# A change to a kernel

A Trainium2 kernel in raw Bass. Each change is traced through the code before it is run; then its result is given, and at the end why.

## The inputs

From the reference program:

~~~python
kernel_name = 'mk_gnn_resnorm_d4_gnn_r8_03eb74'
~~~

The reference program's inputs, by name, type and shape:

~~~text
x: float32 [1250, 1024]
src: int32 [21250]
dst: int32 [21250]
edge_type_8: int32 [21250]
L0_gnn_W: float32 [1024, 1024]
L0_gnn_b: float32 [1024]
L1_gnn_W_self0: float32 [1024, 1024]
L1_gnn_W_neigh0: float32 [1024, 1024]
L1_gnn_b0: float32 [1024]
L1_gnn_W_self1: float32 [1024, 1024]
L1_gnn_W_neigh1: float32 [1024, 1024]
L1_gnn_b1: float32 [1024]
L2_gnn_rms_w: float32 [1024]
L2_gnn_W_down: float32 [1024, 256]
L2_gnn_Wl: float32 [256, 256]
L2_gnn_Wr: float32 [256, 256]
L2_gnn_att: float32 [4, 64]
L2_gnn_W_up: float32 [256, 1024]
L3_gnn_weight: float32 [8, 1024, 1024]
L3_gnn_root: float32 [1024, 1024]
L3_gnn_bias: float32 [1024]
L3_gnn_w_gate: float32 [2048, 1024]
L3_gnn_b_gate: float32 [1024]
~~~

## The kernel

This version passes the check below. Parts that the changes do not touch are left out, as marked.

~~~python
from contextlib import ExitStack
import concourse.bass as bass
from concourse import mybir
F32 = mybir.dt.float32
F32R = mybir.dt.float32r
F16 = mybir.dt.float16
I32 = mybir.dt.int32
ALU = mybir.AluOpType
ACT = mybir.ActivationFunctionType
AX = mybir.AxisListType
N = 1250
D = 1024
# ... lines 13 to 49 left out
        self.h, self.step, self.n, self.at, self.total = h, step, 0, {}, 0
    def tick(self, *key):
        self.n += self.step
        self.at[key] = self.n
        return self.h, self.step
# ... lines 55 to 72 left out
    def at(self, *key):
        return self.tiles[self.of.get(key, 0)]
# ... lines 75 to 95 left out
def program(nc, x, xt, src, dst, ety, w0, b0, ws0, wn0, bb0, ws1, wn1, bb1, rmsw, wdown, wl, wr, att, wup, wupt,
            wrel, wslab, root, bias, wgate, bgate, out):
    ctx = ExitStack()
    with ctx:
        def at(name, shape, dt, kb):
            return nc.alloc_sbuf_tensor_at(name, shape, dt, offset=BASE + int(kb * KB))
# ... lines 102 to 118 left out
        XD = dram("XD", (2, 128, NT, D), F16)
# ... lines 120 to 129 left out
        P, V, A, G = steps("tensor_done"), steps("vector_done"), steps("scalar_done"), steps("gpsimd_done")
# ... lines 131 to 143 left out
        xw_out, ww_out = [landed(f"xw_out{i}") for i in range(3)], [landed(f"ww_out{i}") for i in range(2)]
        slab_w, u_out = [landed(f"slab_w{i}") for i in range(6)], [landed(f"u_out{i}") for i in range(NU)]
        u_in, v_in, xd_out, xd_in = [landed(f"u_in{i}") for i in range(4)], landed("v_in"), landed("xd_out"), landed("xd_in")
        xd_first = landed("xd_first")
        rows_in, em_put = [landed(f"rows_in{i}") for i in range(2)], landed("em_put")
        em_in, bd_in = [landed(f"em_in{i}") for i in range(2)], [landed(f"bd_in{i}") for i in range(2)]
        wu_in, x2_in, bg_in, acc_in = landed("wu_in"), landed("x2_in"), landed("bg_in"), landed("acc_in")
        ws_in, gd_out, gd_in = [landed(f"ws_in{i}") for i in range(6)], landed("gd_out"), landed("gd_in")
        tr_in, w3_in = [landed(f"tr_in{i}") for i in range(NA)], [landed(f"w3_in{i}") for i in range(3)]
        xs_in, out_put = [landed(f"xs_in{i}") for i in range(3)], [landed(f"out_put{i}") for i in range(8)]
        psum = Banks([ctx.enter_context(nc.psum_tensor(f"ps{i}", [128, 512], F32)) for i in range(8)], P.h)
        ident = at("ident", [128, 128], F32, 0)
        lmask = at("lmask", [128, 128], F32, 0.5)
        neg = at("neg", [128, 250], F32, 2)
        zero_w = at("zero_w", [128, N], F32, 200.46875)
        bc = at("bc", [128, D], F32, 3)
        ei = at("ei", [EP, 3, ET], I32, 7)
        cnt = at("cnt", [EP, 2, ET], F32, 9)
        adr = at("adr", [EP, 2, ET], I32, 10.375)
        ef = at("ef", [EP, 3, ET], F32, 11.75)
        key = at("key", [EP, 2, ET], F32, 13.75)
        dup = at("dup", [EP, 2, ET], F32, 15.125)
        tt = [at(f"tt{i}", [128, 256], F32, 11.75 + i) for i in range(5)]
        trash_i = at("trash_i", [128, 2], I32, 17.5)
        trash = at("trash", [128, 2], F32, 17.53125)
        onesf = at("onesf", [128, 2], F32, 17.59375)
        rw = at("rw", [128, 8], F32, 17.625)
        brel = at("brel", [128, 8], F32, 17.65625)
        bg = at("bg", [128, 8], F32, 17.6875)
        ident16 = at("ident16", [128, 128], F16, 17.71875)
        deg = at("deg", [128, 10], F32, 17.96875)
        dis = at("dis", [128, 10], F32, 18.03125)
        dinv = at("dinv", [128, 10], F32, 18.09375)
        rms = at("rms", [128, 10], F32, 18.15625)
        t10 = at("t10", [128, 10], F32, 18.21875)
        mvb = at("mvb", [128, NT, 2], F32, 18.28125)
        rsd = at("rsd", [128, NT], F32, 18.375)
        vpe = at("vpe", [128, NT], F32, 18.4375)
        nmr = at("nmr", [128, NT], F32, 18.5)
        stb = at("stb", [128, NT, 4, 6], F32, 18.5625)
        onesb = at("onesb", [128, 128], F32R, 18.5625)
        O = 19.5
        eqj = at("eqj", [EP, 8, EP], F16, O + 186.25)
        wt = at("wt", [128, 8, D], F32, O + 40)
        upt = at("upt", [128, 8, 256], F32, O + 137)
        ups = at("ups", [128, 2, 8, 256], F32R, O + 145)
        vf = [at(f"vf{i}", [128, 512], F32, O + 161 + 2 * i) for i in range(3)]
        wmean = at("wmean", [128, 256], F32, O + 167)
        rf = [at(f"rf{i}", [128, 512], F32, O + 168 + 2 * i) for i in range(6)]
        sf = [at(f"sf{i}", [128, 2, 512], F32R, O + 112 + 4 * i) for i in range(6)]
        xin = at("xin", [128, 8, N], F32, O + 72)
        yraw = at("yraw", [128, NT, D], F32, O)
        bp = at("bp", [128, NT, N], F32R, O + 137)
        slab = [at(f"slab{i}", [128, N], F32, O + 111.5 + 5 * i) for i in range(5)]
        dgj = at("dgj", [128, 2, 128], F32, O + 120)
        dgp = at("dgp", [128, 2, NT], F32, O + 121)
        yhi = at("yhi", [128, NT, D], F32R, O + 40)
        ylo = at("ylo", [128, NT, D], F32R, O + 80)
        xT = at("xT", [128, 8, N], F32, O)
        xtl = at("xtl", [128, 8, N], F32R, O)
        xth = at("xth", [128, 8, N], F32R, O + 39.25)
        am = at("am", [128, NT, N], F32R, O + 78.5)
        zt = [at(f"zt{i}", [128, D], F32, kb) for i, kb in enumerate((3, 11.75, O + 128, O + 132))]
        hhi = at("hhi", [128, NT, 256], F32R, O + 127.5)
        hlo = at("hlo", [128, NT, 256], F32R, O + 137.5)
        wb = [at(f"wb{i}", [128, 2, 8, 256], F32R, O + 147.5 + 16 * i) for i in range(2)]
        wp = [at(f"wp{i}", [128, 8, 128], F32, O + 179.5 + 4 * i) for i in range(2)]
        lt = [at(f"lt{i}", [128, D], F32, O + 163.5 + 4 * i) for i in range(NL)]
        zl = [at(f"zl{i}", [128, D], F32, kb) for i, kb in enumerate(
            (11.75, O + 147.5, O + 151.5, O + 155.5, O + 159.5, O + 179.5, O + 183.5))]
        t3 = [at("t31", [128, 256], F32, 1), at("t32", [128, 256], F32, 2), tt[4]]
        wd = at("wd", [128, 8, 256], F32, O + 127.5)
        wlr = at("wlr", [128, 2, 2, 256], F32, O + 135.5)
        xd = at("xd", [128, 2, N], F32, O + 94.5)
        wds = at("wds", [128, 2, 8, 256], F32R, O + 78.5)
        xlx = at("xlx", [128, NT, 4, 65], F32, O + 150)
        xrn = at("xrn", [128, NT, 256], F32, O + 160.25)
        atb = at("atb", [128, 256], F32, O + 171)
        zg = at("zg", [128, NT, 256], F32, O + 139.5)
        ed = at("ed", [128, NT, 4], F32, O + 187.5)
        wraw2 = [at(f"wraw2{i}", [128, 8, 128], F32, O + 172.25 + 4 * i) for i in range(3)]
        whl2 = [at(f"whl2{i}", [128, 2, 8, 128], F32R, O + 78.5 + 8 * i) for i in range(3)]
        wus = at("wus", [128, 2, 8, 256], F32R, O + 111.5)
        ones = at("ones", [128, 128], F32, 0.5)
        xw_t = [at(f"xw_t{i}", [128, 418], F32, 1 + 1.65625 * i) for i in range(3)]
        wa_t = at("wa_t", [128, 256], F32, 6)
        wb_t = [at(f"wb_t{i}", [128, 2, 2, 128], F32R, 11.75 + 2 * i) for i in range(2)]
        sw = [at(f"sw{i}", [128, 512], F32, O + 172.25 + 2 * ((i + 2) % 6)) for i in range(6)]
        sl = [at(f"sl{i}", [128, 2, 512], F32R, kb) for i, kb in enumerate(
            [O + v for v in (103.5, 107.5, 160.25, 164.25, 86.5, 90.5, 94.5, 98.5, 78.5, 82.5)] + [11.75])]
        ue = [at(f"ue{i}", [128, 512], F32, kb) for i, kb in enumerate((1, 3, 5, O + 168.25))]
        wmx = at("wmx", [128, 16 * NBR], F32, 17)
        rsx = at("rsx", [128, NBR, NT], F32, 17.25)
        sc = at("sc", [128, NBR], F32, 17.40625)
        smx = at("smx", [128, NBR + 1], F32, 17.4375)
        gl = [at(f"gl{i}", [EP, NB, 256], F32, O + 129 + 5 * i) for i in range(2)]
        gr = [at(f"gr{i}", [EP, NB, 256], F32, O + 139 + 5 * i) for i in range(2)]
        ee = at("ee", [EP, ET, 4], F32, O + 184.5)
        eb = [at(f"eb{i}", [128, N, 4], F32, O + 19.75 * i) for i in range(2)]
        pb = [at(f"pb{i}", [128, N], F32, O + 40 + 4.90625 * i) for i in range(6)]
        pt = [at(f"pt{i}", [128, 4, 128], F32, O + 128 + 2 * i) for i in range(NPT)]
        gn = at("gn", [128, NT, 256], F32, O + 160.25)
        gT = at("gT", [128, 2, N], F32, O + 170.25)
        wu = at("wu", [128, 2, D], F32, O + 180.25)
        mx = at("mx", [128, 2, 4], F32, O + 69.5)
        rd = at("rd", [128, 2, 4], F32, O + 69.5625)
        nb = [at(f"nb{i}", [128, N], F32, 1 + 5 * i) for i in range(2)]
        z3 = [at(f"z3{i}", [128, D], F32, O + 4 * i) for i in range(NT)]
        back, mid = (O + 40, O) if NBR % 2 == 0 else (O, O + 40)
        mh = at("mh", [128, 8, 640], F32R, mid)
        ml = at("ml", [128, 8, 640], F32R, mid + 20)
        xhb = at("xhb", [128, NT, D], F16, back)
        xob = at("xob", [128, NT, D], F16, back + 20)
        x3p = [[at(f"x3p{i}{t}", [128, D], F16, (O + 4 * (i - 1) if i else 13) + 2 * t) for t in range(2)] for i in range(NT)]
        a16 = [at(f"a16{i}", [128, NT, 640], F16, O + 80 + 12.5 * i) for i in range(2)]
        acc = at("acc", [128, 8, N], F32, O + 121)
        wraw = [at(f"wraw{i}", [128, 8, 128], F32, O + 160.25 + 4 * i) for i in range(3)]
        whl = [at(f"whl{i}", [128, 2, 8, 128], F32R, O + (105, 113, 172.25)[i]) for i in range(3)]
        ar = [at(f"ar{i}", [128, 640], F32, 1 + 2.5 * i) for i in range(NA)]
        tmp = [at(f"tmp{i}", [128, 384], F32, 8.5 + 1.5 * i) for i in range(3)]
        ib = at("ib", [128, 640], F32, O + 180.25)
        rsb = at("rsb", [128, N], F32, O + 182.75)
        gs = at("gs", [128, 2, 2, 640], F32R, O + 93)
        gsh = at("gsh", [128, 2, N], F32R, O + 160.25)
        gsl = at("gsl", [128, 2, N], F32R, O + 170.25)
        ws = [at(f"ws{i}", [128, 2, 2, 128], F32R, O + 93 + 2 * i) for i in range(6)]
        vv = at("vv", [128, 2, 2, D], F32R, O + 105)
        uu = [at(f"uu{i}", [128, NT, 2, 512], F32, O + 40 - 40 * i) for i in range(2)]
        yy = [at(f"yy{i}", [128, NT, 2, 2, 512], F16, O + 40 - 40 * i) for i in range(2)]
        ty = [at(f"ty{i}", [128, 512], F32, 13 + 2 * i) for i in range(2)]
        ones_h = at("ones_h", [128, 128], F16, O + 187.75)
        graw = at("graw", [128, 2, 640], F32, O + 88)
        on = [at(f"on{i}", [128, D], F32, O + 80 + 4 * i) for i in range(2)]
        on_end = [at(f"on_end{i}", [128, D], F32, mid + 4 * i) for i in range(5)]
        zz = [at(f"zz{i}", [128, 384], F32, 13 + 1.5 * i) for i in range(3)]
        xs = [at(f"xs{i}", [128, 640], F32, 1 + 2.5 * i) for i in range(3)]
        gw = [at(f"wt{i}", [128, 2, 2, 128], F32R, O + (103, 180.25)[i]) for i in range(2)]
        sage_weights = ((wn0, ws0), (wn1, ws1))
        diag = EM.rearrange("a (b h) -> (a b) h", h=4)
        heads = [(i, h) for i in range(NT) for h in range(4)]
        tiles2 = [t[o] for t in (root, wgate[1]) for o in range(8)]
        tiles3 = [wrel[rel, o] for h, rel in HALVES[BH:] for o in range(8)] + [wgate[0][o] for _ in range(2) for o in range(8)]
        TILES = [[[5 * h, 5 * h + 1, 5 * h + 2], [5 * h + 3, 5 * h + 4]] for h in range(2)]
        def groups_of(k0):
            return list(range(4 * k0, min(4 * k0 + 4, NT)))
        def four(ps, r):
            return ps[:, :].rearrange("p (m c) -> p m c", m=4)[:, :, 0:r]
        def tensor(pe):
            w = Waits(pe)
            psum.start()
            def sum_of(ap, pairs):
                for q, (l, r) in enumerate(pairs):
                    i = pe.matmul(ap, l, r, start=(q == 0), stop=(q == len(pairs) - 1))
                return i
            def turn(ps, blocks):
                for o, i, q in blocks:
                    ins = pe.transpose(o, i, q)
                return ins
            def equal_keys(n, ts):
                ps = psum.take("eq", n, ts[0], n=5)
                w.wait_ge(*V("key"))
                w.wait_ge(*G("const"))
                w.wait_ge(*psum.empty("eq", n, ts[0]))
                for m, t in enumerate(ts):
                    i = pe.matmul(ps[0:EP, EP * m:EP * m + EP], key[:, n, t:t + 1].broadcast_to([EP, EP]),
                                  ident[0:EP, 0:EP], start=True, stop=True)
                i.then_inc(*P.tick("eq", n, ts[0]))
            def project(n):
                i, j = n // 2, n % 2
                r, c = ROWS[i], slice(512 * j, 512 * j + 512)
                ps = psum.take("y", n, n=5)
                w.wait_ge(*paced[0]("w0"))
                w.wait_ge(*paced[1]("w0"))
                w.wait_ge(*psum.empty("y", n))
                sum_of(ps[0:r, :], [(xin[:, k, 128 * i:128 * i + r], wt[:, k, c]) for k in range(8)]).then_inc(*P.tick("y", n))
            def fold(q):
                g, k = q // 8, q % 8
                w.wait_ge(*V("sf", q))
                for m in range(2):
                    c = slice(128 * m, 128 * m + 128)
                    if k == 0:
                        ps = psum.take("fold", g, m, b=5 + (2 * g + m) % 3)
                        w.wait_ge(*psum.empty("fold", g, m))
                    ps, t = psum.at("fold", g, m), sf[q % 6]
                    pe.matmul(ps[:, :], ups[:, 0, k, c], t[:, 0, :], start=(k == 0), stop=False)
                    pe.matmul(ps[:, :], ups[:, 0, k, c], t[:, 1, :], start=False, stop=False)
                    i = pe.matmul(ps[:, :], ups[:, 1, k, c], t[:, 0, :], start=False, stop=(k == 7))
                    if k == 7:
                        i.then_inc(*P.tick("fold", g, m))
                    elif m == 1:
                        i.then_inc(*P.tick("sf", q))
                if k == 7:
                    P.at["sf", q] = P.n
            for ts, _ in DUP0:
                equal_keys(0, ts)
            ps = psum.take("wmean", n=5)
            w.wait_ge(*up_in("up"))
            w.wait_ge(*psum.empty("wmean"))
            sum_of(ps[:, 0:256], [(onesf[:, 0:1].broadcast_to([128, 128]), upt[:, k, :]) for k in range(8)]).then_inc(*P.tick("wmean"))
            more = iter(DUP1)
            for n in range(20):
                project(n)
                for ts, _ in [g for _, g in zip(range(3), more)]:
                    equal_keys(1, ts)
                for q in FOLD[n]:
                    fold(q)
            rs = [psum.take("rowsum", c, b=5 + c) for c in range(3)]
            for k in range(NT):
                r = ROWS[k]
                if k == 0:
                    for c in range(3):
                        w.wait_ge(*psum.empty("rowsum", c))
                w.wait_ge(*V("onesb"))
                w.wait_ge(*V("bp", k))
# ... lines 358 to 596 left out
            def count(n, h, av):
                for c, (o0, cn) in enumerate(HC[h]):
                    ps = psum.take("cnt", n, c)
                    w.wait_ge(*V("ones_h"))
                    w.wait_ge(*psum.empty("cnt", n, c))
                    sum_of(ps[:, 0:cn], [(ones_h[0:ROWS[k], :], av[0:ROWS[k], k, o0:o0 + cn])
# ... lines 603 to 691 left out
        def vector(dve):
# ... lines 693 to 930 left out
                    turned_rows("hT", 0)
                for q in range(4):
                    for i in range(NT):
                        r = ROWS[i]
                        if q == 0 and i + 1 < NT:
                            if layer == 0:
                                split_x1(i + 1)
                            else:
                                turned_rows("hT", i + 1)
                        w.wait_ge(*A("hhi", layer, q, i))
                        t = psum.taken_out(V, "hn", layer, q, i)
                        dve.tensor_tensor(hlo[0:r, i, :], psum.at("hn", layer, q, i)[0:r, 0:256],
                                          hhi[0:r, i, :].bitcast(F32), ALU.subtract).then_inc(*t)
                        if q == 0 and i == 8:
                            low_weights(layer, 1, 0)
                    V.at["hlo", layer, q] = V.n
                    for i in range(NT):
                        if layer == 0:
                            finish_inner(q, i)
                        else:
                            finish_outer(q, i)
                        if i == 3 and q < 3:
                            low_weights(layer, 0, q + 1)
                    if q < 3:
                        low_weights(layer, 1, q + 1)
            for i in range(NT):
                turned_rows("x2T", i)
                if i == 3:
                    w.wait_ge(*wd_in("atb"))
                    w.wait_ge(*P("so", 1, 3, 9))
                    dve.tensor_tensor(wd[:, :, :], wd[:, :, :], rw[:, :, None].broadcast_to([128, 8, 256]),
                                      ALU.mult).then_inc(*V.tick("wd"))
                    w.wait_ge(*A("wds"))
                    dve.tensor_tensor(wds[:, 1, :, :], wd[:, :, :], wds[:, 0, :, :].bitcast(F32),
                                      ALU.subtract).then_inc(*V.tick("wds"))
            w.wait_ge(*V.now())
            dve.tensor_tensor(t10[:, :], rsd[:, :], rsd[:, :], ALU.mult).then_inc(*V.tick())
            w.wait_ge(*V.now())
            dve.tensor_tensor(t10[:, :], t10[:, :], mvb[:, :, 1], ALU.mult).then_inc(*V.tick())
            w.wait_ge(*V.now())
            dve.tensor_scalar(out=vpe[:, :], in0=t10[:, :], scalar1=RMS_EPS, scalar2=None, op0=ALU.add).then_inc(*V.tick("rmsv"))
            rsqrt(dve, w, rms[:, :], vpe[:, :], t10[:, :], "rms")
            w.wait_ge(*V.now())
            w.wait_ge(*P("x2T", 9, 1))
            for s in x2_out:
                w.wait_ge(*s("last"))
            dve.memset(xlx[:, :, :, 64:65], 1.0).then_inc(*V.tick())
            def low2(n):
                w.wait_ge(*A("w2", n))
                dve.tensor_tensor(whl2[n % 3][:, 1, :, :], wraw2[n % 3][:, :, :], whl2[n % 3][:, 0, :, :].bitcast(F32),
                                  ALU.subtract).then_inc(*V.tick("w2", n))
            low2(0)
            low2(1)
            for i in range(NT):
                r, ps = ROWS[i], psum.at("xlr", i)
                w.wait_ge(*P("xlr", i))
                dve.tensor_scalar(out=xlx[0:r, i, :, 0:64], in0=ps[0:r, 0:256].rearrange("p (h d) -> p h d", h=4),
                                  scalar1=rms[0:r, i:i + 1], scalar2=None, op0=ALU.mult).then_inc(*V.tick())
                t = psum.taken_out(V, "xlr", i)
                V.at["xlr", i] = V.n
                dve.tensor_scalar(out=xrn[0:r, i, :], in0=ps[0:r, 256:512], scalar1=rms[0:r, i:i + 1], scalar2=None,
                                  op0=ALU.mult).then_inc(*t)
            w.wait_ge(*A("xd"))
            for i0, i1 in ((0, 5), (5, 9), (9, 10)):
                r, m = ROWS[i0], i1 - i0
                zf = zg[0:r, i0:i1, :].rearrange("p m f -> p (m f)")
                w.wait_ge(*V.now())
                for i in range(i0, i1):
                    dve.tensor_tensor(zg[0:r, i, :].rearrange("p (h d) -> p h d", h=4), xlx[0:r, i, :, 0:64],
                                      xrn[0:r, i, :].rearrange("p (h d) -> p h d", h=4), ALU.add).then_inc(*V.tick())
                w.wait_ge(*V.now())
                dve.scalar_tensor_tensor(out=zf, in0=zf, scalar=0.2, in1=zf, op0=ALU.mult, op1=ALU.max).then_inc(*V.tick())
                w.wait_ge(*V.now())
                dve.tensor_tensor(zg[0:r, i0:i1, :], zg[0:r, i0:i1, :], atb[0:r, None, :].broadcast_to([r, m, 256]),
                                  ALU.mult).then_inc(*V.tick())
                w.wait_ge(*V.now())
                t = V.tick("ed")
                for i in range(i0, i1):
                    V.at["ed", i] = V.n
                dve.tensor_reduce(out=ed[0:r, i0:i1, :].rearrange("p m h -> p (m h)"),
# ... lines 1011 to 1017 stand in the diff
                pv, a = psum.at("wat", n)[:, 0:256].rearrange("p (g c) -> p g c", g=2), n % 2
                w.wait_ge(*A("wb_t", n))
                dve.tensor_tensor(wb_t[a][:, 1, :, :], pv, wb_t[a][:, 0, :, :].bitcast(F32), ALU.subtract).then_inc(
                    *psum.taken_out(V, "wat", n))
                V.at["wb_t", n] = V.n
            def low_slab(q):
                t = sl[q % NS]
                w.wait_ge(*A("slab", q))
                dve.tensor_tensor(t[:, 1, :], sw[q % 6][:, :], t[:, 0, :].bitcast(F32), ALU.subtract).then_inc(*V.tick("slab", q))
                dve.tensor_reduce(out=wmx[:, q:q + 1], in_=sw[q % 6][:, :], axis=AX.X, op=ALU.max,
                                  apply_absolute_value=True).then_inc(*V.tick("wmx", q))
            for b, t0 in enumerate(range(0, ET, NB)):
                a, m = b % 2, min(NB, ET - t0)
                zl_, zr_, to = gl[a][:, 0:m, :], gr[a][:, 0:m, :], ee[:, t0:t0 + m, :].rearrange("p m h -> p (m h)")
                w.wait_ge(*rows_in[a](b))
                dve.tensor_tensor(zl_, zl_, zr_, ALU.add).then_inc(*V.tick())
                w.wait_ge(*V.now())
                dve.scalar_tensor_tensor(out=zr_.rearrange("p m f -> p (m f)"), in0=zl_.rearrange("p m f -> p (m f)"),
                                         scalar=0.2, in1=zl_.rearrange("p m f -> p (m f)"), op0=ALU.mult,
                                         op1=ALU.max).then_inc(*V.tick())
                w.wait_ge(*V.now())
                dve.tensor_tensor(zl_, zr_, atb[0:EP, None, :].broadcast_to([EP, m, 256]), ALU.mult).then_inc(*V.tick())
                w.wait_ge(*V.now())
                dve.tensor_reduce(out=to, in_=zl_.rearrange("p m (h d) -> p (m h) d", h=4), axis=AX.X,
                                  op=ALU.add).then_inc(*V.tick("ee", b))
                for n in range(16):
                    if SPLIT_WA[n] == b:
                        beside(n)
                    if SPLIT2[n] == b and n >= 3:
                        low2(n)
                for q in range(16 * NBR):
                    if SPLIT_SLAB[q] == b:
                        low_slab(q)
            w.wait_ge(*V.now())
            dve.tensor_reduce(out=smx[:, 0:NBR], in_=wmx[:, :].rearrange("p (r q) -> p r q", r=NBR), axis=AX.X,
                              op=ALU.max).then_inc(*V.tick("smx"))
            V.at["s8",] = V.n
            def maxima(i, h):
                r, a = ROWS[i], i % 2
                w.wait_ge(*em_in[a](i))
                if i >= 2:
                    w.wait_ge(*A("exp", i - 2, 3))
                dve.tensor_reduce(out=mx[0:r, a, h:h + 1], in_=eb[a][0:r, :, h], axis=AX.X, op=ALU.max,
                                  negate=True).then_inc(*V.tick("mx", i, h))
            def weigh_late(i):
                r, a, n = ROWS[i], i % 2, (4 * i + 3) % 6
                w.wait_ge(*A("exp", i, 3))
                w.wait_ge(*bd_in[a](i))
                dve.tensor_tensor(pb[n][0:r, :], pb[n][0:r, :], nb[a][0:r, :], ALU.mult).then_inc(*V.tick("weighed", i, 3))
            def normalise(i):
                r, a = ROWS[i], i % 2
                pv = psum.at("att", i)[0:r, 0:260].rearrange("p (h c) -> p h c", h=4)
                w.wait_ge(*P("att", i, 3))
                dve.tensor_scalar(out=rd[0:r, a, :], in0=pv[:, :, 64], scalar1=1e-16, scalar2=None, op0=ALU.add).then_inc(*V.tick())
                w.wait_ge(*V.now())
                dve.reciprocal(rd[0:r, a, :], rd[0:r, a, :]).then_inc(*V.tick())
                w.wait_ge(*V.now())
                t = psum.taken_out(V, "att", i)
                V.at["gn", i] = V.n
                dve.tensor_tensor(gn[0:r, i, :].rearrange("p (h d) -> p h d", h=4), pv[:, :, 0:64],
                                  rd[0:r, a, :, None].broadcast_to([r, 4, 64]), ALU.mult).then_inc(*t)
            w.wait_ge(*P("wat", 15))
            for s in (xl_out, ed_out, *xw_out, *ww_out):
                w.wait_ge(*s("last"))
            for h in range(4):
                maxima(0, h)
            for g, (i, h) in enumerate(heads):
                r = ROWS[i]
                n = (3 * g + 2) % NPT
                ps = psum.at("pt", i, h, 2)
                w.wait_ge(*P("pt", i, h, 2))
                if 3 * g + 2 >= NPT:
                    w.wait_ge(*P("att", *heads[(3 * g + 2 - NPT) // 3]))
                dve.tensor_copy(pt[n][0:128, 0:1, 0:r], four(ps, r)[0:128, 0:1]).then_inc(*V.tick())
                t = psum.taken_out(V, "pt", i, h, 2)
                V.at["pt", i, h] = V.n
                dve.tensor_copy(pt[n][0:98, 1:2, 0:r], four(ps, r)[0:98, 1:2]).then_inc(*t)
                if h == 1:
                    weigh_late(i)
                if i + 1 < NT:
                    maxima(i + 1, h)
                if h == 2 and i > 0:
                    normalise(i - 1)
            normalise(9)
            V.at["s9",] = V.n
            w.wait_ge(*P("s9"))
            w.wait_ge(*A("s9"))
            w.wait_ge(*A("gT", 9))
            for s in em_in:
                w.wait_ge(*s("last"))
            w.wait_ge(*wu_in("wu"))
            def rest_x3(tiles):
                for q in tiles:
                    r = ROWS[q]
                    w.wait_ge(*A("xh", q))
                    dve.scalar_tensor_tensor(out=x3p[q][1][0:r, :], in0=z3[q][0:r, :], scalar=XS, in1=x3p[q][0][0:r, :],
                                             op0=ALU.mult, op1=ALU.subtract).then_inc(*V.tick("xo", q))
            def low_up(r):
                w.wait_ge(*A("v", r))
                dve.tensor_tensor(vv[:, 1, :, :], vv[:, 1, :, :].bitcast(F32), vv[:, 0, :, :].bitcast(F32),
                                  ALU.subtract).then_inc(*V.tick("v", r))
            w.wait_ge(*x2_in("x2"))
            for i in range(NT):
                r = ROWS[i]
                for j in range(2):
                    c = slice(512 * j, 512 * j + 512)
                    w.wait_ge(*P("z3", i, j))
                    dve.tensor_tensor(z3[i][0:r, c], psum.at("z3", i, j)[0:r, :], z3[i][0:r, c], ALU.add).then_inc(
                        *psum.taken_out(V, "z3", i, j))
                    w.wait_ge(*V.now())
                    dve.bn_stats(stb[0:r, i, j, :], z3[i][0:r, c]).then_inc(*V.tick())
                aggregate(i, 2)
                if i == 9:
                    w.wait_ge(*A("gs"))
                    w.wait_ge(*gd_out("gd"))
                    dve.tensor_tensor(gsl[:, :, :], gT[:, :, :], gsh[:, :, :].bitcast(F32), ALU.subtract).then_inc(*V.tick("gs"))
                if i in (4, 9):
                    rstd(dve, w, "rs3", i - 4, i + 1)
            low_up(0)
            w.wait_ge(*P("smx"))
            dve.tensor_reduce(out=smx[0:NBR, NBR:NBR + 1], in_=psum.at("smx")[0:NBR, 0:128], axis=AX.X, op=ALU.max).then_inc(
                *psum.taken_out(V, "smx"))
            w.wait_ge(*V.now())
            dve.tensor_scalar(out=smx[0:NBR, NBR:NBR + 1], in0=smx[0:NBR, NBR:NBR + 1], scalar1=1e-30, scalar2=1.0 / YS,
                              op0=ALU.max, op1=ALU.mult).then_inc(*V.tick())
            w.wait_ge(*V.now())
            dve.reciprocal(smx[0:NBR, NBR:NBR + 1], smx[0:NBR, NBR:NBR + 1]).then_inc(*V.tick("scale"))
            for h in range(2):
                for o in range(8):
                    n = 8 * h + o
                    if h == 1 and o == 0:
                        w.wait_ge(*P("sc"))
                        dve.tensor_copy(sc[:, :], psum.at("sc")[:, 0:NBR]).then_inc(*psum.taken_out(V, "sc"))
                        w.wait_ge(*V.now())
                        for r in range(NBR):
                            dve.tensor_scalar(out=rsx[:, r, :], in0=rsd[:, :], scalar1=sc[:, r:r + 1], scalar2=None,
                                              op0=ALU.mult).then_inc(*V.tick("rsx"))
                    for o0, cn in HC[h]:
                        av = acc[:, o, 640 * h + o0:640 * h + o0 + cn]
                        w.wait_ge(*acc_in("root"))
                        w.wait_ge(*P("root", n, o0))
                        t = psum.taken_out(V, "root", n, o0)
                        V.at["root", n] = V.n
                        dve.tensor_tensor(av, psum.at("root", n, o0)[:, 0:cn], av, ALU.add).then_inc(*t)
                    if n < 10 and n % 2:
                        rest_x3([n // 2])
            w.wait_ge(*P("root", 15, 384))
            def low3(s):
# ... lines 1166 to 1172 stand in the diff
                dve.tensor_tensor(gs[:, 1, :, 0:u], graw[:, :, 0:u], gs[:, 0, :, 0:u].bitcast(F32),
                                  ALU.subtract).then_inc(*V.tick("gs3", h))
            turn = [0]
            def build(r):
                def rest(i, j):
                    a, rk = (2 * i + j) % 2, ROWS[i]
                    w.wait_ge(*A("yh", r, i, j))
                    t = V.tick("yo", r, i, j)
                    V.at["yo", r] = V.n
                    dve.scalar_tensor_tensor(out=yy[r % 2][0:rk, i, j, 1, :], in0=ty[a][0:rk, :], scalar=rsx[0:rk, r, i:i + 1],
                                             in1=yy[r % 2][0:rk, i, j, 0, :], op0=ALU.mult, op1=ALU.subtract).then_inc(*t)
                for i in range(NT):
                    w.wait_ge(*u_in[2 * (r % 2) + i // 5](r))
                    for j in range(2):
                        a, rk = j, ROWS[i]
                        w.wait_ge(*P("y3", r, i, j))
                        if i > 0:
                            w.wait_ge(*V("yo", r, i - 1, j))
                        t = psum.taken_out(V, "y3", r, i, j)
                        V.at["yt", r, i, j] = V.n
                        dve.tensor_tensor(ty[a][0:rk, :], psum.at("y3", r, i, j)[0:rk, :], uu[r % 2][0:rk, i, j, :],
                                          ALU.add).then_inc(*t)
                        if (i, j) != (0, 0):
                            rest(*((i, 0) if j else (i - 1, 1)))
                rest(NT - 1, 1)
            def places(n, rel, h):
                for c, (o0, cn) in enumerate(HC[h]):
                    w.wait_ge(*P("cnt", n, c))
                    w.wait_ge(*V.now())
                    dve.tensor_scalar(out=ib[:, o0:o0 + cn], in0=psum.at("cnt", n, c)[:, 0:cn], scalar1=1.0,
                                      scalar2=sc[:, rel:rel + 1] if n < BH else XS, op0=ALU.max, op1=ALU.mult).then_inc(
                        *psum.taken_out(V, "cnt", n, c))
                    w.wait_ge(*V.now())
                    dve.reciprocal(ib[:, o0:o0 + cn], ib[:, o0:o0 + cn]).then_inc(*V.tick())
            def add_to_acc(n, rel, h, o):
                for c, (o0, cn) in enumerate(HC[h]):
                    q = turn[0] % 3
                    turn[0] += 1
                    av = acc[:, o, 640 * h + o0:640 * h + o0 + cn]
                    w.wait_ge(*P("wm", n, o, c))
                    w.wait_ge(*V.now())
                    dve.tensor_tensor(tmp[q][:, 0:cn], psum.at("wm", n, o, c)[:, 0:cn], ib[:, o0:o0 + cn],
                                      ALU.mult).then_inc(*psum.taken_out(V, "wm", n, o, c))
                    w.wait_ge(*V.now())
                    if rel == 0:
                        w.wait_ge(*bg_in("bg"))
                        w.wait_ge(*G("root", 8 * h + o))
                        dve.scalar_tensor_tensor(out=av, in0=tmp[q][:, 0:cn], scalar=brel[:, o:o + 1], in1=av, op0=ALU.add,
                                                 op1=ALU.add).then_inc(*V.tick())
                    else:
                        dve.tensor_tensor(av, tmp[q][:, 0:cn], av, ALU.add).then_inc(*V.tick())
            w.wait_ge(*xd_first("x3", 0))
            build(0)
            rest_x3(range(5, NT))
            for n, (h, rel) in enumerate(HALVES[0:BH]):
                places(n, rel, h)
                for o in range(8):
                    add_to_acc(n, rel, h, o)
                    if o == 3 and n in UP_AT:
                        low_up(UP_AT[n])
                    if o == 4 and n == BH - 1:
                        low3(0)
                        low3(1)
                if n % 2 == 0 and rel + 1 < NBR:
                    build(rel + 1)
            for n, (h, rel) in enumerate(HALVES):
                if n < BH:
                    continue
                for f in range(8):
                    for c, (o0, cn) in enumerate(HC[h]):
                        w.wait_ge(*A("mh", n, f, c))
                        t = psum.taken_out(V, "agg", n, f, c)
                        V.at["ml", n, f, c] = V.n
                        dve.tensor_tensor(ml[:, f, o0:o0 + cn], psum.at("agg", n, f, c)[:, 0:cn],
                                          mh[:, f, o0:o0 + cn].bitcast(F32), ALU.subtract).then_inc(*t)
                    if f == 0:
                        places(n, rel, h)
                for o in range(8):
                    s = 8 * (n - BH) + o
                    add_to_acc(n, rel, h, o)
# ... lines 1253 to 2233 left out
~~~

## The check

Each version is built for the chip and then run in the instruction-level simulator with its race detector on. The run must end, and the outputs must be finite and agree with the reference within bounds. A version can fail by a data race, a semaphore race, a deadlock, NaN or inf, wrong values, a read of memory that it has not written, or a refusal by the build. The simulator fills memory that was never written with NaN and refuses most reads of bytes that still belong to an earlier tile.

## Change 1, to the kernel above

~~~diff
--- before.py
+++ after.py
@@ -1011,7 +1011,7 @@
                                   in_=zg[0:r, i0:i1, :].rearrange("p m (h d) -> p (m h) d", h=4), axis=AX.X,
                                   op=ALU.add).then_inc(*t)
             low2(2)
-            dve.memset(ones[:, :], 1.0).then_inc(*V.tick("ones"))
+            dve.memset(ones_h[:, :], 1.0).then_inc(*V.tick("ones_h"))
             for s in (*t_out, *t_in):
                 w.wait_ge(*s("last"))
             def beside(n):
@@ -1166,7 +1166,6 @@
                 w.wait_ge(*A("w3", s))
                 dve.tensor_tensor(whl[s % 3][:, 1, :, :], wraw[s % 3][:, :, :], whl[s % 3][:, 0, :, :].bitcast(F32),
                                   ALU.subtract).then_inc(*V.tick("w3", s))
-            dve.tensor_copy(ones_h[:, :], ones[:, :]).then_inc(*V.tick("ones_h"))
             def load_g(h):
                 u = HW[h]
                 w.wait_ge(*A("gs3", h))
~~~

### Trace

1. Hunk 1, after `low2(2)`: the fp32 memset of `ones` (tick key "ones") becomes an fp16 memset of `ones_h` (tick key "ones_h"). Hunk 2, before `load_g`: the `tensor_copy(ones_h, ones)` and its tick go. Touched: SBUF buffers `ones` and `ones_h`, the VectorE counter, and the reader `count` on TensorE. No PSUM bank, pool tag or shape changes.

2. Legality. `ones_h = at("ones_h", [128, 128], F16, O + 187.75)` is 256 bytes per partition in SBUF, start element-aligned. A VectorE memset of fp16 into SBUF meets no PSUM write rule, and 1.0 is exact. This point closes.

3. Counter values. One tick at the old first place stays, with another key; the tick at the old second place disappears. `tick` adds the step at build time, so later keys shift by one step together with their waits. No wait exceeds the increments issued. `V("ones_h")` now resolves to a smaller value, met much earlier. Does a wait on `V("ones")` remain somewhere? Any TensorE user of `ones` would sit in left-out lines; the printed ones show only the removed copy.

4. Place of the memset in time. VectorE runs it after the `ed` reduce and before the `rows_in` loop over `b`, so before "smx", the attention heads, z3 and root. Old place: after `w.wait_ge(*P("root", 15, 384))`. Who owns the bytes between the two places?

5. Address sums, relative to O in KiB. `ones_h`: 187.75 to 188.0.
   - `ee` starts at 184.5. `ei` bounds it: 3·ET·4 bytes fit in 2 KiB, so ET ≤ 170 and `ee` ends at or below 187.16. Clear.
   - `ed`: 187.5 + 160 bytes = 187.656. Clear.
   - `zl[6]`: 183.5 + 4 = 187.5. `wp[1]`: 183.5 + 4 = 187.5. Clear.
   - `rsb`: 182.75 + 4.883 = 187.633. `ib`: 180.25 + 2.5. `gw[1]`: 180.25 + 2. Clear.
   - `eqj` starts at 186.25 and may reach these bytes, but belongs to the early duplicate-key phase, before the memset.
   - `wu = at("wu", [128, 2, D], F32, O + 180.25)`: 2·1024·4 = 8192 bytes, so 180.25 to 188.25. This covers all of `ones_h`.

6. When is `wu` written? Its load overlaps `ee` (184.5 on) and `ed` (187.5 on). VectorE writes `ee` in the `rows_in` loop, after the memset, and the attention phase depends on that data; `wu` cannot be resident over it before then. VectorE then has `w.wait_ge(*wu_in("wu"))` after `V.at["s9",]`, just before the z3 adds. So the load falls between the `ee` work and z3, after the new memset and before the old copy. The issuing line is left out, but these neighbours place it.

7. Is the overwrite a race first? Its issuer must follow the `ee` work, which lies behind the memset on VectorE's counter, so memset then DMA would be ordered. TensorE uses `wu` for z3 before it reaches `count`, so DMA then read would be ordered too. Nothing printed shows an unordered pair, though the issuing waits are not visible.

8. What does `count` read? `sum_of(ps[:, 0:cn], [(ones_h[0:ROWS[k], :], av[...])...` waits on `V("ones_h")`, already satisfied, and no later instruction rewrites ones. Byte offset 187.75 − 180.25 = 7.5 KiB into `wu`: `wu[:, 1, 896:960]`, 64 fp32 weights read as 128 fp16 values per partition. The even columns are low mantissa halves, effectively random if the weights have full fp32 mantissas. A random fp16 pattern has exponent 31 with chance 1/32, so about four NaN or inf entries per even column over 128 rows.

9. Effect. An inf or NaN in the stationary operand times a zero or count in `av` gives NaN or inf in that PSUM row. `places` applies max with 1.0, multiply and `reciprocal` into `ib`; `add_to_acc` multiplies by `ib` into `acc`. First trip n = 0 is already hit, a middle n and the last n likewise, as `ones_h` is never rewritten. Were the low halves tame, counts would still be finite and wrong.

10. Weighing. The moved write is clobbered by the `wu` load on every schedule. The likely first symptom is NaN or inf in the counts; wrong finite values come second, an unseen race or unseen wait on "ones" behind that.

Verdict before the run: it produces NaN or inf (chance of passing: 4 in 100).

### Result

The version read memory that it had not written, or went out of bounds.

~~~text
RuntimeError: Attempt to read data for sbuf tensor ones_h_288 (id: 245) accessed memory that's potentially conflicting with
  - wu_216 (line 101, 
~~~

## Trying a fix

Steps 5, 6 and 8 found this fault: the message names `ones_h` against `wu_216`, whose span 180.25 to 188.25 covers 187.75; the text is cut there. `ones_h` needs bytes free from the early memset until `count`; the dead tile `ones` leaves such bytes at 0.5.

~~~diff
--- before.py
+++ after.py
@@ -272,5 +272,5 @@
         yy = [at(f"yy{i}", [128, NT, 2, 2, 512], F16, O + 40 - 40 * i) for i in range(2)]
         ty = [at(f"ty{i}", [128, 512], F32, 13 + 2 * i) for i in range(2)]
-        ones_h = at("ones_h", [128, 128], F16, O + 187.75)
+        ones_h = at("ones_h", [128, 128], F16, 0.5)
         graw = at("graw", [128, 2, 640], F32, O + 88)
         on = [at(f"on{i}", [128, D], F32, O + 80 + 4 * i) for i in range(2)]
~~~

The fp16 tile takes 0.5 to 0.75 KiB, above `ident`, which ends at 0.5, and below the tiles that start at 1. Only `lmask` and `ones` share it in the printed lines, and the passing kernel overwrote `lmask` at the same memset. The early value then lasts until `count`. The risk is a left-out tile or reader of these bytes late in the kernel; that looks small, since the late copy once read `ones` there. Chance of passing: 94 in 100.

The patched version passed the check.

The run confirms that 0.5 to 0.75 KiB holds `ones_h` safely until its reads; the patched version was not run on a chip. The patch cures the fault and gives up no part of the change. Calling `ones` a "dead tile" rested partly on left-out lines. Its definition stays behind, unused by the printed lines. A direct memset where the old copy stood is another place to mend, at the price of the early write.

## Why change 1 failed

A value at a fixed address lasts only while no other tile is written over its bytes. In the passing kernel the early value waited in `ones`, and the copy first wrote `ones_h` after `w.wait_ge(*P("root", 15, 384))`, behind VectorE's waits on `P("z3", i, j)`. By the code's addresses a chip would be harmed too: `count` would multiply by pieces of weights (not run).

The trace in hindsight. The cause was reached, but the forecast symptom was not the one reported: the trace expected NaN or inf, while the read itself was refused. Steps 5 and 6 decided it.

Step 10 is false in "The likely first symptom is NaN or inf in the counts": the check refuses a read of bytes that belong to another tile, so the matmul never delivers a value. The arithmetic of steps 8 and 9 describes what might follow without that refusal (not run).

No race was reported before the refusal, which fits step 7. Step 6 inferred the load's place, since the issuing line is left out. Step 3's question about other users of `ones` is answered by the patched version: nothing printed writes that tile any more, and half its bytes now go to `ones_h`, so a read of it would be refused, yet the run passes.

To carry over. When an initialising write to a tile at a fixed address is moved earlier, add up every tile that overlaps those bytes. Check that none of them is written between the new place and the last read, and that none still holds a value to be read at the new place. In this simulator most such reads are refused before their values can matter.
